# A change to a kernel

A Trainium2 kernel in raw Bass. Each change is traced through the code before it is run; then its result is given, and at the end why.

## The inputs

From the reference program:

~~~python
kernel_name = 'mk_prb_d1_jaxref_r4_e43d69'
_drawn_inputs = setup_inputs
def setup_inputs(seed: int=0):
    np.random.seed(seed)
    _w = jnp.asarray
    def _L0_attn_setup():
        import jax, jax.numpy as jnp
        import numpy as np
        import math
        D_MODEL = 256
        NUM_HEADS = 16
        D_HEAD = D_MODEL // NUM_HEADS
        N_FREQ = D_HEAD // 2 + 1
        COMPRESSION_RATIO = 0.5
        def _spectral_filter(t, mask):
            tf = jnp.fft.rfft(t, axis=-1)
            tf = tf * mask
            return jnp.fft.irfft(tf, n=t.shape[-1], axis=-1).astype(t.dtype)
        key = jax.random.key(seed)
        k_x, k_qkv, k_out, k_b, k_m = jax.random.split(key, 5)
        B, S = (2, 512)
        x = jax.random.normal(k_x, (B, S, D_MODEL), dtype=jnp.float32)
        w_qkv = jax.random.normal(k_qkv, (D_MODEL, 3 * D_MODEL), dtype=jnp.float32) / math.sqrt(D_MODEL)
        w_out = jax.random.normal(k_out, (D_MODEL, D_MODEL), dtype=jnp.float32) / math.sqrt(D_MODEL)
        b_out = jax.random.normal(k_b, (D_MODEL,), dtype=jnp.float32) * 0.01
        init_logit = math.log(COMPRESSION_RATIO / (1.0 - COMPRESSION_RATIO))
        mask_logits = init_logit + 0.1 * jax.random.normal(k_m, (N_FREQ,), dtype=jnp.float32)
        return {'x': x, 'w_qkv': w_qkv, 'w_out': w_out, 'b_out': b_out, 'mask_logits': mask_logits}
    _L0_attn_in = _L0_attn_setup()
    def _L0_ffn_setup():
        import jax, jax.numpy as jnp
        import numpy as np
        import math
        BETA = 0.9
        THRESHOLD = 1.0
        NUM_STEPS = 5
        ALPHA = 2.0
        @jax.custom_vjp
        def spike_fn(u):
            return (u > 0).astype(u.dtype)
        def _spike_fwd(u):
            return (spike_fn(u), u)
        def _spike_bwd(u, g):
            s = jnp.pi / 2.0 * ALPHA * u
            return (g * (ALPHA / 2.0) / (1.0 + s * s),)
        spike_fn.defvjp(_spike_fwd, _spike_bwd)
        key = jax.random.key(seed)
        k1, k2, k3 = jax.random.split(key, 3)
        n_embd = 256
        x = jax.random.normal(k1, (4, 512, n_embd), dtype=jnp.float32)
        W_fc = jax.random.normal(k2, (4 * n_embd, n_embd), dtype=jnp.float32) / math.sqrt(n_embd)
        W_proj = jax.random.normal(k3, (n_embd, 4 * n_embd), dtype=jnp.float32) / math.sqrt(4 * n_embd)
        return {'x': x, 'W_fc': W_fc, 'W_proj': W_proj}
    _L0_ffn_in = _L0_ffn_setup()
    _d = {'L0_attn_x': _L0_attn_in['x'], 'L0_attn_w_qkv': _L0_attn_in['w_qkv'], 'L0_attn_w_out': _L0_attn_in['w_out'], 'L0_attn_b_out': _L0_attn_in['b_out'], 'L0_attn_mask_logits': _L0_attn_in['mask_logits'], 'L0_ffn_W_fc': _L0_ffn_in['W_fc'], 'L0_ffn_W_proj': _L0_ffn_in['W_proj']}
    _x0 = _d['L0_attn_x']
    _d['L0_attn_x'] = jax.random.normal(jax.random.fold_in(jax.random.key(seed), 1), (2, 2048, 256), dtype=_x0.dtype)
    del _x0
    return _d
def setup_inputs(seed=0):
    import zlib
    import numpy as np
    out = dict(_drawn_inputs(seed))
    spreads = {}
    factors = {'L0_attn_b_out': 7.009, 'L0_attn_mask_logits': 35.705}
    for name, (base, spread) in spreads.items():
        noise = np.random.default_rng([zlib.crc32(name.encode()), seed]).standard_normal(out[name].shape)
        drawn = base * np.exp(spread * noise) if base else spread * noise
        out[name] = jnp.asarray(drawn.astype(out[name].dtype))
    for name, factor in factors.items():
        out[name] = (out[name] * factor).astype(out[name].dtype)
    return out
~~~

## The kernel

This version passes the check below. Parts that the changes do not touch are left out, as marked.

~~~python
from contextlib import ExitStack
import numpy as np
import concourse.bass as bass
from concourse import mybir
P = 128
B, S, D = 2, 2048, 256
H, DH = 16, 16
F = 4 * D
NF = DH // 2 + 1
TOK = B * S
KC = D // P
NT = TOK // P
TB = S // P
BLK = 512
NB = TOK // BLK
KT = BLK // P
QB = 2 * H * DH // P
FC = F // P
HALF = S // 2
UNITS = 2 * TB
STEPS = 2 * TB
LEAD = 8
FIRST_MAX = 2 * (UNITS - LEAD)
ALONE = STEPS * (B * H - 1) + LEAD
LAG = 2
PRESETS = 7
WARM = 10
FIRST = 6
PS = 4
QK_BANKS = 2
USES = 3
KEYS = 4 * 16
QUERIES = 4 * 16
SHIFT = 8 * 16
SIDE = 4 * DH
SPIKES = 5
AFTER_COPY = (2, 10, 26)
END_EARLY = [t for t in range(NB) if t % 4 < 3]
END_LATE = [t for t in range(NB) if t % 4 == 3]
END_ORDER = END_EARLY + END_LATE
END_PIECES = (slice(0, 2), slice(2, 3), slice(3, 4))
BETA = 0.9
EPS = 1e-5
SCALE = float(DH) ** -0.5
# ... lines 45 to 47 left out
ALU = mybir.AluOpType
ACT = mybir.ActivationFunctionType
AX = mybir.AxisListType.X
def build(nc, x, wqk, wv, wout, bout, logits, wfc, wproj, dft, eye, out):
    with ExitStack() as ctx:
        def sb(name, shape, dt=F32):
            return ctx.enter_context(nc.sbuf_tensor(name, shape, dt))
        def sem(name):
            return ctx.enter_context(nc.semaphore(name))
        qk_dram = nc.dram_tensor("qk_scratch", [2, H, DH, 2, TOK], F32, kind="Internal").ap()
        xnT = sb("xnT", [P, KC, TOK])
# ... lines 59 to 65 left out
        probs = sb("probs", [P, PS, HALF])
# ... lines 67 to 79 left out
        pmax = sb("pmax", [P, TB, 4])
        half_sb = sb("half_sb", [P, BLK])
        nmax = sb("nmax", [P, 8])
        shift = sb("shift", [P, 32])
        shiftT = sb("shiftT", [P, 32])
        rden = sb("rden", [P, TB // 2])
        stats = sb("stats", [P, KT, 6])
        meanvar = sb("meanvar", [P, KT, 2])
        rstd = sb("rstd", [P, 5, KT])
        carrier = sb("carrier", [P, 2])
        filt = sb("filt", [P, 4])
        x_in = attnT[:, 0, 0:2 * KT * D].rearrange("p (b k d) -> p b k d", b=2, k=KT)
        x_norm = attnT[:, 0, 2 * KT * D:4 * KT * D].rearrange("p (b k d) -> p b k d", b=2, k=KT)
        xb = probs[:, 0:2, :].rearrange("p b (c t) -> p b c t", c=KC)
        hilo = [[t.rearrange("p (c t) -> p c t", c=2) for t in
                 (probs[:, 2, :], probs[:, 3, :], relu_sb[:, :, :].rearrange("p f t -> p (f t)"),
                  hid_sb[:, :, :].rearrange("p f t -> p (f t)"))],
                [attnT[:, 1, w * HALF:(w + 1) * HALF].rearrange("p (c t) -> p c t", c=2) for w in range(QB)]]
        early = counts[:, :, :].bitcast(F32).rearrange("p a b -> p (a b)")
        dft_sb, gated_sb, filter_sb = (early[:, k * P:(k + 1) * P] for k in range(3))
        at = 3 * P
        wqk_raw = early[:, at:at + QB * D].rearrange("p (b d) -> p b d", b=QB)
        at += QB * D
        wqk_sb = early[:, at:at + KC * QB * P].rearrange("p (c e) -> p c e", c=KC)
        at += KC * QB * P
        wv_sb = early[:, at:at + KC * D].rearrange("p (c e) -> p c e", c=KC)
        at += KC * D
        assert at <= NT * D // 2
        ends = [xnT[:, t // 4, (t % 4) * KT * D:(t % 4 + 1) * KT * D].rearrange("p (k d) -> p k d", k=KT) for t in range(NB)]
        ring = ctx.enter_context(nc.psum_tensor("ring", [P, 3, HALF], F32))
        banks = ctx.enter_context(nc.psum_tensor("banks", [P, 2, BLK], F32))
        po, misc = banks[:, 0, :], banks[:, 1, :]
        even_slot, max_slot, odd_slot = (ring[:, k, :] for k in range(3))
        def first_part(n):
            if n < 2 * TB:
                return n % TB // 2, n // TB * 2 + n % 2
            return TB // 2 + (n - 2 * TB) // 2, n % 2
        def late_copy(g):
            return FIRST < g < ALONE and g % STEPS in AFTER_COPY
# ... lines 119 to 129 left out
        def copies_until(g):
            return sum(late_copy(k) for k in range(0, g + 1, 2))
        def score_slot(g):
            return ring[:, places[g - g % 2][1 + g % 2], :]
        def unit_slot(g):
            return ring[:, places[g - g % 2][0], :]
        def unit_of(s):
            turn, at = divmod((s - LEAD) % UNITS, TB)
            return turn * TB // 2 + at % (TB // 2), at // (TB // 2)
# ... lines 139 to 147 left out
        late_in = sem("late_in")
        preset = sem("preset")
        filt_act = sem("filt_act")
        filt_dve = sem("filt_dve")
        filter_done = sem("filter_done")
        filter_taken = sem("filter_taken")
        fold_done = sem("fold_done")
        fold_taken = sem("fold_taken")
        x_landed = [sem(f"x_landed{i}") for i in range(2)]
        first_x = [sem(f"first_x{k}") for k in range(KT)]
        ln_step = sem("ln_step")
        var_ready = sem("var_ready")
        std_ready = sem("std_ready")
        ln_done = sem("ln_done")
        tr_done = sem("tr_done")
        xb_ready = sem("xb_ready")
        xnt_copied = sem("xnt_copied")
        qk_ready = sem("qk_ready")
        hi_ready = sem("hi_ready")
        lo_done = sem("lo_done")
        stored = [[sem(f"stored{i}_{k}") for k in range(2)] for i in range(QB)]
        v_ready = sem("v_ready")
        v_taken = sem("v_taken")
        keys_in = [[sem(f"keys_in{b}_{piece}") for piece in range(2)] for b in range(B)]
        queries_in = [[sem(f"queries_in{b}_{piece}") for piece in range(2)] for b in range(B)]
        halved = sem("halved")
# ... lines 174 to 206 left out
        end_out = sem("end_out")
        x_blocks = x.rearrange("b (n k p) d -> (b n) p k d", k=KT, p=P)
        out_blocks = out.rearrange("b (n k p) d -> (b n) p k d", k=KT, p=P)
        def use(i, k):
            return USES * i + 2 + k
        DOWN, UP_A, UP_B = range(USES)
        def end_place(t, k):
            return proj_end[(t + (t == NB - 1 and k == KT - 1)) % 3]
        def qk_psum(t, w):
            return mx[:, w - QK_BANKS, :] if t < 5 and w >= QK_BANKS else banks[:, w % QK_BANKS, :]
        block = ctx.enter_context(nc.Block())
        @block.sync
        def _(sp):
            for k in range(KT):
                sp.dma_start(x_in[:, 0, k, :], x_blocks[0][:, k, :]).then_inc(first_x[k], 16)
            sp.dma_start(ident[:], eye).then_inc(ident_in, 16)
            sp.dma_start(wqk_raw, wqk).then_inc(wqk_in, 16)
            sp.dma_start(wv_sb, wv.rearrange("(c p) e -> p c e", p=P)).then_inc(wv_in, 16)
            sp.dma_start(x_in[:, 1], x_blocks[1]).then_inc(x_landed[1], 16)
            def store_block(t):
                for w in range(QB):
                    g = w % 2
                    sp.wait_ge(lo_done, QB * t + w + 1 + QK_BANKS)
                    for part in range(2):
                        dst = qk_dram[w // 2, g * 8:(g + 1) * 8, :, part, t * BLK:(t + 1) * BLK].rearrange("h d t -> (h d) t")
                        sp.dma_start(dst, hilo[t % 2][w][:, part, :]).then_inc(stored[w][t % 2], 16)
            def load_keys(h, b, piece):
                cols, tok = (slice(at + piece * HALF, at + (piece + 1) * HALF) for at in (0, b * S))
                keys = qk_dram[1, h, :, :, tok].rearrange("d r t -> (d r) t")
                for group in range(4):
                    sp.dma_start(kst[b][group * 2 * DH:(group + 1) * 2 * DH, cols].bitcast(F32),
                                 keys).then_inc(keys_in[b][piece], 16)
            def load_queries(h, b, piece):
                cols, tok = (slice(at + piece * HALF, at + (piece + 1) * HALF) for at in (0, b * S))
                for side in range(2):
                    for part in range(2):
                        r = side * SIDE + part * 2 * DH
                        queries = qk_dram[0, h, :, part:part + 1, tok].broadcast_to([DH, 2, HALF])
                        sp.dma_start(qst[b][r:r + 2 * DH, cols].bitcast(F32), queries).then_inc(queries_in[b][piece], 16)
            def store_shift(n, half):
                sp.wait_ge(shift_turned, n + 1)
                cols = slice(half * HALF, (half + 1) * HALF)
                for side in range(2):
                    dst = shift_rows[side * SIDE:side * SIDE + 2, cols].rearrange("r (t j q) -> r t j q", j=4, q=32)
                    for j in range(4):
                        sp.dma_start(dst[:, :, j, :].bitcast(F32), shiftT[32 * j:32 * j + 16, :]).then_inc(shift_in, 16)
            def move_output(i, half):
                n, h, b = 2 * i + half, i // 2, i % 2
                sp.wait_ge(out_turned, n + 1)
                row, col = h * DH % P, b * S + half * HALF
                dst = attnT[row:row + DH, h * DH // P, col:col + HALF].rearrange("e (t j q) -> e t j q", j=4, q=32)
                for j in range(4):
                    src = o_turned[half][32 * j:32 * j + DH, :].rearrange("e (t q) -> e t q", q=32)
                    sp.dma_start(dst[:, :, j, :], src).then_inc(out_moved[b][half], 16)
            def wait_stored(times):
                for w in range(QB):
                    for k in range(2):
                        sp.wait_ge(stored[w][k], 32 * times)
            for t in range(NB):
# ... lines 266 to 273 left out
                if t == NB - 2:
                    sp.wait_ge(preset, PRESETS)
                    store_shift(0, 0)
            for piece in range(2):
# ... lines 278 to 314 left out
            for t in range(NB):
                for part in ((slice(0, KT),) if t < NB - 1 else END_PIECES):
                    sp.wait_ge(end_sum, t + 1 + (END_PIECES.index(part) if t == NB - 1 else 0))
                    sp.dma_start(out_blocks[t][:, part, :], ends[t][:, part, :]).then_inc(end_out, 16)
            sp.wait_ge(end_out, 16 * (NB - 1 + len(END_PIECES)))
        @block.gpsimd
        def _(pool):
            pool.memset(lif[:, 4, :], 0.0).then_inc(preset, 1)
            for i in range(2):
                pool.wait_ge(preset, 1 + 2 * i)
                pool.memset(vst[i][:, :, DH:DH + 1], 1.0).then_inc(preset, 1)
                pool.wait_ge(preset, 2 + 2 * i)
                pool.memset(vst[i][:, :, DH + 1:32], 0.0).then_inc(preset, 1)
            pool.wait_ge(preset, 5)
            pool.memset(ones[:, :].bitcast(F32), 1.0).then_inc(preset, 1)
            pool.wait_ge(preset, 6)
            pool.memset(shift_rows[:, :].bitcast(F32), 0.0).then_inc(preset, 1)
            pool.sem_inc(tr_done, 2)
            pool.sem_inc(xnt_copied, 2)
            pool.sem_inc(lo_done, QK_BANKS)
            pool.sem_inc(mx_taken, 2)
            pool.sem_inc(exp_done, 2)
            pool.sem_inc(pv_done, PS)
            pool.sem_inc(squared, 2)
            for free in (v_taken, lif_done):
                pool.sem_inc(free, 1)
            with pool.Fori(0, NB // 2) as n:
                for p in range(2):
                    t = 2 * n + p
                    pool.wait_ge(xb_ready, t + 1)
                    pool.tensor_copy(xnT[:, :, bass.ds(t * BLK, BLK)], xb[:, p]).then_inc(xnt_copied, 1)
            def stage_v(h, b, after):
                pool.wait_ge(pv_done, after)
                pool.tensor_copy(vst[b][:, :, 0:DH],
                                 v_all[:, b * TB:(b + 1) * TB, bass.ds(h * DH, DH)]).then_inc(vst_ready, 1)
            pool.wait_ge(v_taken, NB + 1)
            stage_v(0, 0, PS)
            mem, decayed, upd, acc, zeros, *spks = (lif[:, k, :] for k in range(7))
            LIF_LINKS = 4 * (SPIKES - 1) + 2
            def square(tile, part, k):
                c = slice(part * FC // 2, (part + 1) * FC // 2)
                pool.wait_ge(misc_taken, use(tile - 1, k) + 1)
                pool.tensor_tensor(hid_sb[:, c], relu_sb[:, c], relu_sb[:, c], ALU.mult).then_inc(squared, 1)
            square(0, 0, UP_A)
            def head(h, b, last=False):
                i = 2 * h + b
                if not last:
                    stage_v(h + b, 1 - b, STEPS * i + PS)
                square(i, 1, UP_B)
# ... lines 364 to 366 left out
                pool.tensor_scalar(spks[0], y_sb[:], 1.0, None, ALU.is_gt)
                pool.tensor_scalar(decayed, y_sb[:], BETA, None, ALU.mult).then_inc(lif_step, 1)
                for step in range(1, SPIKES):
                    pool.wait_ge(lif_step, n + 1)
# ... lines 371 to 375 left out
                    pool.tensor_scalar(spks[step % 2], mem, 1.0, None, ALU.is_gt)
                    pool.tensor_scalar(decayed, mem, BETA, None, ALU.mult).then_inc(lif_step, 1)
                    n += 4
                pool.wait_ge(lif_step, n + 1)
                pool.tensor_tensor(acc, acc, spks[(SPIKES - 1) % 2], ALU.add).then_inc(lif_step, 1)
                pool.wait_ge(lif_step, n + 2)
                pool.tensor_tensor(carrier[:, 1:2], zeros[:, 0:1], zeros[:, 0:1], ALU.add)
                pool.tensor_copy(counts[:, bass.ds(i, 1), :].rearrange("p a d -> p (a d)"), acc).then_inc(lif_done, 1)
                if not last:
                    square(i + 1, 0, UP_A)
            for h in range(H - 1):
# ... lines 387 to 390 left out
        @block.scalar
        def _(act):
            act.dma_start(filt[:, 0:1], logits).then_inc(logits_in, 16)
            act.dma_start(dft_sb, dft).then_inc(dft_in, 16)
            act.wait_ge(logits_in, 16)
            act.activation(filt[:, 1:2], filt[:, 0:1], ACT.Exp, scale=-1.0).then_inc(filt_act, 1)
            def deviation(t):
                act.wait_ge(var_ready, t + 1)
                act.activation(rstd[:, 1, :], rstd[:, 0, :], ACT.Sqrt).then_inc(std_ready, 1)
            def take_transposed(t, p):
                act.wait_ge(tr_done, t + 1 + 2)
                act.wait_ge(xnt_copied, t + 1)
                act.activation(xb[:, p], even_slot.rearrange("p (c e) -> p c e", c=KC),
                               ACT.Copy).then_inc(xb_ready, 1)
            def load_x(t):
                act.wait_ge(ln_done, t - 1)
                act.dma_start(x_in[:, t % 2], x_blocks[t]).then_inc(x_landed[t % 2], 16)
            def take_high(t, w):
                act.wait_ge(qk_ready, QB * t + w + 1)
                if t > 1:
                    act.wait_ge(stored[w][t % 2], 32 * (t // 2))
                act.activation(hilo[t % 2][w][:, 0, :].bitcast(F32R), qk_psum(t, w), ACT.Copy).then_inc(hi_ready, 1)
            def take_v(t):
                act.wait_ge(v_ready, t + 1)
                act.activation(v_all[:, bass.ds(t * KT, KT), :], odd_slot.rearrange("p (k d) -> p k d", k=KT),
                               ACT.Copy).then_inc(v_taken, 1)
            deviation(0)
            act.wait_ge(filter_done, 1)
            act.activation(filter_sb, odd_slot[:, 0:P], ACT.Copy).then_inc(filter_taken, 1)
            take_transposed(0, 0)
            act.wait_ge(fold_done, 1)
            act.activation(wqk_sb, max_slot.rearrange("p (c e) -> p c e", c=KC), ACT.Copy).then_inc(fold_taken, 1)
            load_x(2)
            deviation(1)
            for t in range(NB):
                for w in range(QB):
                    take_high(t, w)
                    if w == 0 and t < NB - 3:
                        load_x(t + 3)
                    if t == 4 and w == 1:
                        deviation(6)
                if t < NB - 1:
                    take_transposed(t + 1, (t + 1) % 2)
                if t < 4:
                    deviation(t + 2)
                if t == 4:
                    deviation(7)
                    act.activation(filt[:, 1:2], filt[:, 0:1], ACT.Exp)
                take_v(t)
            def exponentials(g, s):
                act.wait_ge(score_ready, g + 1)
                act.wait_ge(pv_done, g + 1)
                act.activation(probs[:, s % PS, :], score_slot(g), ACT.Exp, scale=SCALE).then_inc(exp_done, 1)
            def take_half(p):
                act.wait_ge(half_ready, p + 1)
                act.wait_ge(half_max, p)
                act.activation(half_sb[:], unit_slot(2 * p)[:, BLK:2 * BLK], ACT.Copy).then_inc(half_taken, 1)
            def take_up(tile, part, k):
                act.wait_ge(misc_full, use(tile - 1, k) + 1)
                act.wait_ge(squared, 2 * tile + part + 1)
                act.activation(relu_sb[:, part * FC // 2:(part + 1) * FC // 2, :],
                               misc.rearrange("p (f t) -> p f t", f=FC // 2), ACT.Relu).then_inc(misc_taken, 1)
            def head(h, b, last=False):
                i = 2 * h + b
                for s in range(FIRST, STEPS + FIRST):
                    if s % 2 == 0 and (s < LEAD or not last):
                        take_half((STEPS * i + s) // 2)
                    if s == 9:
                        take_up(i, 1, UP_B)
                    if s == 25:
                        act.wait_ge(misc_full, use(i, DOWN) + 1)
                        act.wait_ge(lif_done, i + 1)
                        act.activation(y_sb[:], misc[:, 0:D], ACT.Copy).then_inc(misc_taken, 1)
                    if s == 33 and not last:
                        take_up(i + 1, 0, UP_A)
                    if s < STEPS or not last:
                        exponentials(STEPS * i + s, s)
            act.wait_ge(xnt_copied, NB + 2)
            for s in range(FIRST):
                if s % 2 == 0:
                    take_half(s // 2)
                if s in (2, 3):
                    act.wait_ge(stored[s - 2][0], 32 * (NB // 2))
                if s == 1:
                    for w in (2, 3):
                        act.wait_ge(stored[w][0], 32 * (NB // 2))
                    take_up(0, 0, UP_A)
# ... lines 478 to 484 left out
        def _(pe):
            def transpose_block(t, p):
                pe.wait_ge(ln_done, t + 1)
                for c in range(KC):
                    for k in range(KT):
                        mm = pe.transpose(even_slot[:, c * BLK + k * P:c * BLK + (k + 1) * P],
                                          x_norm[:, p, k, c * P:(c + 1) * P], ident[:])
                mm.then_inc(tr_done, 1)
            def make_filter():
                pe.wait_ge(filt_dve, 3)
                pe.matmul(odd_slot[:, 0:P], dft_sb, gated_sb, start=True, stop=True).then_inc(filter_done, 1)
            def fold_filter(w):
                pe.wait_ge(filter_taken, 1)
                pe.wait_ge(wqk_in, 16)
                for c in range(KC):
                    mm = pe.matmul(max_slot[:, c * BLK + w * P:c * BLK + (w + 1) * P],
                                   wqk_raw[:, w, c * P:(c + 1) * P], filter_sb,
                                   start=True, stop=True)
                if w == QB - 1:
                    mm.then_inc(fold_done, 1)
            def first_max(n):
                (tile, chunk), c = first_part(n), n % 2
                pe.wait_ge(mx_taken, n + 1)
                if n < 2:
                    pe.wait_ge(lo_done, QB * 4 + QK_BANKS + n + 1 + QK_BANKS)
                if n in (0, TB):
                    pe.wait_ge(keys_in[0][n // TB], KEYS)
                if n in (0, 2 * TB):
                    pe.wait_ge(queries_in[0][n // (2 * TB)], QUERIES)
                pe.matmul(mx[:, c, :], qst[0][:, tile * P:(tile + 1) * P], kst[0][:, chunk * BLK:(chunk + 1) * BLK],
                          start=True, stop=True).then_inc(mx_ready, 1)
            def project_qk(t, p, n=None):
                pe.wait_ge(xb_ready, t + 1)
                for w in range(QB):
                    pe.wait_ge(lo_done, QB * t + w + 1 if t > 5 or (t == 5 and w >= QK_BANKS) else
                               max(QB * (t - 1) + w + 1, 0) + QK_BANKS)
                    for c in range(KC):
                        mm = pe.matmul(qk_psum(t, w), wqk_sb[:, c, w * P:(w + 1) * P], xb[:, p, c, :],
                                       start=(c == 0), stop=(c == KC - 1))
                        if c == KC - 1:
                            mm.then_inc(qk_ready, 1)
                        if n is not None:
                            first_max(n + 2 * w + c)
            def project_v(t, p, n=None, tiles=range(KT)):
                pe.wait_ge(v_taken, t + 1)
                for k in tiles:
                    for c in range(KC):
                        mm = pe.matmul(odd_slot[:, k * D:(k + 1) * D], xb[:, p, c, k * P:(k + 1) * P], wv_sb[:, c, :],
                                       start=(c == 0), stop=(c == KC - 1))
                        if k == KT - 1 and c == KC - 1:
                            mm.then_inc(v_ready, 1)
                        if n is not None:
                            first_max(n + 2 * k + c)
            def next_transpose(t, p):
                pe.wait_ge(xb_ready, t)
                transpose_block(t, p)
            pe.wait_ge(preset, 1)
            for n in range(WARM):
                pe.matmul(max_slot[:, 0:D], lif[:, 4, 0:P], lif[:, 4, :], start=True, stop=True)
            make_filter()
            for w in range(QB // 2):
                fold_filter(w)
            pe.wait_ge(ident_in, 16)
            transpose_block(0, 0)
            for w in range(QB // 2, QB):
                fold_filter(w)
            pe.wait_ge(wv_in, 16)
            pe.wait_ge(xb_ready, 1)
            project_v(0, 0, tiles=range(KT // 2))
            pe.wait_ge(fold_taken, 1)
            for t in range(NB):
                project_qk(t, t % 2, TB * (t - 5) if t > 4 else None)
                if t < NB - 1:
                    next_transpose(t + 1, (t + 1) % 2)
                project_v(t, t % 2, TB * (t - 5) + 8 if t > 4 else None, range(KT) if t else range(KT // 2, KT))
            def rows_of(side):
                return slice(side * SIDE, (side + 1) * SIDE)
            def maximum(g, s, b, c, side):
                (tile, part), rows = unit_of(s), rows_of(side)
                key = (2 * part + c) * BLK
                return pe.matmul(unit_slot(g)[:, c * BLK:(c + 1) * BLK], qst[b][rows, tile * P:(tile + 1) * P],
                                 kst[b][rows, key:key + BLK], start=True, stop=True)
            def scores(g, s, b, side, c):
                half, kt = s // TB, s % TB
                q = half * HALF + c * BLK
                pe.matmul(score_slot(g)[:, c * BLK:(c + 1) * BLK], kst[b][rows_of(side), kt * P:(kt + 1) * P],
                          qst[b][rows_of(side), q:q + BLK], start=True, stop=False)
            def shifted(g, s, side, c):
                q = s // TB * HALF + c * BLK
                mm = pe.matmul(score_slot(g)[:, c * BLK:(c + 1) * BLK], ones[rows_of(side), :],
                               shift_rows[rows_of(side), q:q + BLK], start=False, stop=True)
                if c == 1:
                    mm.then_inc(score_ready, 1)
            def times_v(g, s, b):
                half, kt = s // TB, s % TB
                quarters = probs[:, s % PS, :].rearrange("p (t j q) -> p j t q", j=4, q=32)
                pe.wait_ge(exp_done, g + 1 + 2)
                for j in range(4):
                    mm = pe.matmul(po[32 * j:32 * (j + 1), half * D:(half + 1) * D], vst[b][:, kt, :],
                                   quarters[:, j], start=(kt == 0), stop=(kt == TB - 1))
                mm.then_inc(pv_done, 1)
            def taken(g):
                return FIRST_MAX + 2 + g + 1
            def score_free(x):
# ... lines 589 to 602 left out
                else:
                    pe.wait_ge(exp_done, x + 2)
            def pair(h, b, s, last=False, share=None):
                i = 2 * h + b
                g = STEPS * i + s
# ... lines 608 to 612 left out
                if ahead:
# ... lines 614 to 623 left out
                    if share:
                        share(1, 0)
                    maximum(g, s, mb, 1, 0 if share else 1).then_inc(half_ready, 1)
                    if share:
                        share(1, 1)
                if scored:
                    if s % STEPS == 0:
                        pe.wait_ge(shift_in, SHIFT * (2 * i + (3 if s else 1)))
                    if s == TB:
                        pe.wait_ge(shift_in, SHIFT * (2 * i + 2))
# ... lines 634 to 663 left out
                if ahead:
# ... lines 665 to 668 left out
                    if late_copy(g + 2):
                        mm.then_inc(odd_ready, 1)
                    if share:
                        share(0, 1)
# ... lines 673 to 680 left out
            def up(tile, f, side, c):
                return pe.matmul(misc[:, (f % 4) * P:(f % 4 + 1) * P], wfc_sb[rows_of(side), c, f * P:(f + 1) * P],
                                 xnT[rows_of(side), c, tile * P:(tile + 1) * P],
                                 start=(side == 1 and c == 0), stop=(side == 0 and c == KC - 1))
            def down(f, side):
                return pe.matmul(misc[:, 0:D], hid_sb[rows_of(side), f, :], wproj_sb[rows_of(side), f, :],
                                 start=(f == 0 and side == 1), stop=(f == FC - 1 and side == 0))
            def share_of(i, last):
                def share(s, side, c):
# ... lines 690 to 698 left out
                    if s <= 8:
                        mm = up(i, 3 + s // 2, side, c)
                        if ends and s in (0, 8):
                            mm.then_inc(misc_full, 1)
                    if s == 10 and opens:
                        pe.wait_ge(misc_taken, use(i, DOWN))
# ... lines 705 to 709 left out
                    if 10 <= s <= 24 and c == 0:
                        mm = down((s - 10) // 2, side)
                        if side == 0 and s == 24:
                            mm.then_inc(misc_full, 1)
                    if s == 26 and opens:
                        pe.wait_ge(misc_taken, use(i, UP_A))
                    if s == 34 and opens:
                        pe.wait_ge(misc_taken, use(i, UP_B))
                    if s >= 26:
                        mm = up(i + 1, (s - 26) // 2, side, c)
                        if ends and s == 32:
                            mm.then_inc(misc_full, 1)
                    if side == 1 and c == (0 if 10 <= s <= 24 else 1):
                        mm.then_inc(upper_share, 1)
                return share
            def head(h, b, last=False):
                share = share_of(2 * h + b, last)
                for s in range(FIRST, STEPS + FIRST, 2):
                    pair(h, b, s, last, (lambda side, c: share(s, side, c)) if s <= 24 or not last else None)
            def up_whole(tile, f):
                for c in range(KC):
                    mm = pe.matmul(misc[:, (f % 4) * P:(f % 4 + 1) * P], wfc_sb[:, c, f * P:(f + 1) * P],
                                   xnT[:, c, tile * P:(tile + 1) * P], start=(c == 0), stop=(c == KC - 1))
                return mm
            pe.wait_ge(wfc_in, 16)
            pe.wait_ge(xnt_copied, NB + 2)
            pe.wait_ge(lo_done, QB * NB + QK_BANKS)
            for f in range(3):
                up_whole(0, f)
            first_share = share_of(0, False)
            for s in range(0, FIRST, 2):
                pair(0, 0, s, share=lambda side, c: first_share(s, side, c))
            for h in range(H - 1):
                for b in range(B):
                    head(h, b)
# ... lines 745 to 747 left out
            for t in range(NB):
                pe.wait_ge(out_moved[t * BLK // S][t * BLK % S // HALF], 64 * H)
                if t >= 3:
                    pe.wait_ge(end_sum, t - 2)
                for k in range(KT):
                    tok = t * BLK + k * P
                    if t == NB - 1 and k == KT - 1:
                        pe.wait_ge(end_sum, t - 1)
                    for c in range(KC):
                        mm = pe.matmul(end_place(t, k)[:, k, :], attnT[:, c, tok:tok + P], wout_sb[:, c, :],
                                       start=(c == 0), stop=(c == KC - 1))
                    if t == NB - 1 and k + 1 in [part.stop for part in END_PIECES[:-1]]:
                        mm.then_inc(end_proj, 1)
                mm.then_inc(end_proj, 1)
        @block.vector
        def _(dve):
            LN_LINKS = 7
            def block_stats(t):
                base, p = LN_LINKS * t, t % 2
                if t:
                    dve.wait_ge(x_landed[p], 16 * (t // 2 + p))
                for k in range(KT):
                    if t == 0:
                        dve.wait_ge(first_x[k], 16)
                    last = dve.bn_stats(stats[:, k, :], x_in[:, p, k, :])
                last.then_inc(ln_step, 1)
                dve.wait_ge(ln_step, base + 1)
                dve.memset(carrier[:, 0:1], 0.0)
                for k in range(KT):
                    last = dve.bn_aggr(meanvar[:, k, :], stats[:, k, :])
                last.then_inc(ln_step, 1)
                dve.wait_ge(ln_step, base + 2)
                dve.tensor_scalar(rstd[:, 0, :], meanvar[:, :, 1], EPS, None, ALU.add).then_inc(var_ready, 1)
            def block_rstd(t):
                base = LN_LINKS * t
                dve.wait_ge(std_ready, t + 1)
                dve.reciprocal(rstd[:, 2, :], rstd[:, 1, :]).then_inc(ln_step, 1)
                dve.wait_ge(ln_step, base + 3)
                dve.tensor_tensor(rstd[:, 3, :], rstd[:, 2, :], rstd[:, 2, :], ALU.mult).then_inc(ln_step, 1)
                dve.wait_ge(ln_step, base + 4)
                dve.tensor_tensor(rstd[:, 4, :], rstd[:, 3, :], rstd[:, 0, :], ALU.mult).then_inc(ln_step, 1)
                dve.wait_ge(ln_step, base + 5)
                dve.tensor_scalar(rstd[:, 3, :], rstd[:, 4, :], -0.5, 1.5, ALU.mult, ALU.add).then_inc(ln_step, 1)
                dve.wait_ge(ln_step, base + 6)
                dve.tensor_tensor(rstd[:, 4, :], rstd[:, 3, :], rstd[:, 2, :], ALU.mult).then_inc(ln_step, 1)
            def block_scale(t):
                p = t % 2
                dve.wait_ge(ln_step, LN_LINKS * t + 7)
                dve.wait_ge(tr_done, t + 1)
                for k in range(KT):
                    last = dve.tensor_scalar(x_norm[:, p, k, :], x_in[:, p, k, :], meanvar[:, k, 0:1],
                                             rstd[:, 4, k:k + 1], ALU.subtract, ALU.mult)
                last.then_inc(ln_done, 1)
            def normalise(t):
                block_stats(t)
                block_rstd(t)
                block_scale(t)
            def gate_filter():
                dve.wait_ge(filt_act, 1)
                dve.tensor_scalar(filt[:, 2:3], filt[:, 1:2], 1.0, None, ALU.add).then_inc(filt_dve, 1)
                dve.wait_ge(filt_dve, 1)
                dve.reciprocal(filt[:, 3:4], filt[:, 2:3]).then_inc(filt_dve, 1)
                dve.wait_ge(filt_dve, 2)
                dve.wait_ge(dft_in, 16)
                dve.tensor_scalar(gated_sb, dft_sb, filt[:, 3:4], None, ALU.mult).then_inc(filt_dve, 1)
            def first_max(n):
                tile, chunk = first_part(n)
                dve.wait_ge(mx_ready, n + 1)
                dve.tensor_reduce(pmax[:, tile, chunk:chunk + 1], mx[:, n % 2, :], AX, ALU.max).then_inc(mx_taken, 1)
            def even_max(g, s):
                tile, part = unit_of(s)
                dve.wait_ge(mx_ready, FIRST_MAX + g + 1)
                dve.tensor_reduce(pmax[:, tile, 2 * part:2 * part + 1], unit_slot(g)[:, 0:BLK], AX,
                                  ALU.max).then_inc(mx_taken, 1)
            def even_half(g, s):
                tile, part = unit_of(s)
                dve.wait_ge(half_taken, g // 2 + 1)
                dve.tensor_reduce(pmax[:, tile, 2 * part + 1:2 * part + 2], half_sb[:], AX, ALU.max).then_inc(half_max, 1)
# ... lines 826 to 838 left out
            def halve(n, part, chunks):
                dve.wait_ge(mx_taken, chunks + 2)
                dve.tensor_scalar(part, part, 0.5, None, ALU.mult).then_inc(halved, 1)
            def low_part(t, w):
                dve.wait_ge(hi_ready, QB * t + w + 1)
                dve.tensor_tensor(hilo[t % 2][w][:, 1, :].bitcast(F32R), qk_psum(t, w), hilo[t % 2][w][:, 0, :],
                                  ALU.subtract).then_inc(lo_done, 1)
            def split_shift(link, n, half, chunks=None):
                if link == 0:
                    dve.wait_ge(mx_taken, chunks + 2)
# ... lines 849 to 894 left out
            def take_output(h, b, half):
                n = 2 * (2 * h + b) + half
                dve.wait_ge(pv_done, (n + 1) * TB + PS)
                dve.transpose(o_sb[:, half, :, :].rearrange("p t e -> p (t e)"),
                              po[:, half * D:(half + 1) * D]).then_inc(po_taken, 1)
            def weigh_output(n):
                dve.wait_ge(po_taken, n + 1)
                dve.reciprocal(rden[:], o_sb[:, n % 2, :, DH]).then_inc(den_ready, 1)
            def scale_output(n):
                dve.wait_ge(den_ready, n + 1)
                dve.tensor_tensor(o_scaled[:, :, 0:DH], o_sb[:, n % 2, :, 0:DH],
                                  rden[:, :].rearrange("p (t a) -> p t a", a=1).broadcast_to([P, TB // 2, DH]),
                                  ALU.mult).then_inc(normalised, 1)
            def turn_output(n):
                dve.wait_ge(normalised, n + 1)
                if n >= 2:
                    past = n // 2 - 1
                    dve.wait_ge(out_moved[past % 2][n % 2], 64 * (past // 2 + 1))
                else:
                    dve.wait_ge(o_blank, 1)
                dve.transpose(o_turned[n % 2][:], o_scaled[:, :, :].rearrange("p t e -> p (t e)")).then_inc(out_turned, 1)
            def end_bias_of(t):
                dve.wait_ge(end_x[t], 16)
                dve.tensor_tensor(ends[t], ends[t], bout_sb[:, :].rearrange("p (k d) -> p k d", k=1).broadcast_to([P, KT, D]),
                                  ALU.add).then_inc(end_bias, 1)
            def end_base_of(t):
                dve.wait_ge(end_bias, END_ORDER.index(t) + 1)
                dve.wait_ge(lif_done, min(4 * t + 5, NT + 1))
                dve.scalar_tensor_tensor(out=ends[t], in0=counts[:, t * KT:(t + 1) * KT, :], scalar=1.0 / SPIKES,
                                         in1=ends[t], op0=ALU.mult, op1=ALU.add).then_inc(end_base, 1)
# ... lines 925 to 979 left out
            for t in range(NB):
# ... lines 981 to 983 left out
                for part in ((slice(0, KT),) if t < NB - 1 else END_PIECES):
                    dve.wait_ge(end_proj, t + 1 + (END_PIECES.index(part) if t == NB - 1 else 0))
                    dve.tensor_tensor(ends[t][:, part, :], end_place(t, part.start)[:, part, :], ends[t][:, part, :],
                                      ALU.add).then_inc(end_sum, 1)
FREQS = list(range(NF)) + list(range(1, DH // 2))
def real_dft():
    e = np.arange(DH)
    rows = np.zeros((DH, DH))
    for r, f in enumerate(FREQS):
        weight = (1.0 if f in (0, DH // 2) else 2.0) / DH
        wave = np.cos if r < NF else np.sin
        rows[r] = np.sqrt(weight) * wave(2 * np.pi * f * e / DH)
    full = np.zeros((P, P), np.float32)
    for g in range(P // DH):
        full[g * DH:(g + 1) * DH, g * DH:(g + 1) * DH] = rows
    return full
def kernel(L0_attn_x, L0_attn_w_qkv, L0_attn_w_out, L0_attn_b_out, L0_attn_mask_logits, L0_ffn_W_fc, L0_ffn_W_proj):
# ... lines 1001 to 1018 left out
    args = {
        name: nc.dram_tensor(name, a.shape, mybir.dt.from_np(a.dtype), kind="ExternalInput").ap()
        for name, a in arrays.items()
    }
    out = nc.dram_tensor("out", (B, S, D), F32, kind="ExternalOutput").ap()
# ... lines 1024 to 1027 left out
~~~

## The check

Each version is built for the chip and then run in the instruction-level simulator with its race detector on. The run must end, and the outputs must be finite and agree with the reference within bounds. A version can fail by a data race, a semaphore race, a deadlock, NaN or inf, wrong values, a read of memory that it has not written, or a refusal by the build. The simulator fills memory that was never written with NaN and refuses most reads of bytes that still belong to an earlier tile.

## Change 1, to the kernel above

~~~diff
--- before.py
+++ after.py
@@ -28,6 +28,8 @@
 FIRST = 6
 PS = 4
 QK_BANKS = 2
+TURNED = range(1, 6)
+MOVES = (0, 2, 3, 3)
 USES = 3
 KEYS = 4 * 16
 QUERIES = 4 * 16
@@ -90,7 +92,7 @@
         filt = sb("filt", [P, 4])
         x_in = attnT[:, 0, 0:2 * KT * D].rearrange("p (b k d) -> p b k d", b=2, k=KT)
         x_norm = attnT[:, 0, 2 * KT * D:4 * KT * D].rearrange("p (b k d) -> p b k d", b=2, k=KT)
-        xb = probs[:, 0:2, :].rearrange("p b (c t) -> p b c t", c=KC)
+        xt = probs[:, 0:2, :].rearrange("p b (k d) -> p b k d", k=KT)
         hilo = [[t.rearrange("p (c t) -> p c t", c=2) for t in
                  (probs[:, 2, :], probs[:, 3, :], relu_sb[:, :, :].rearrange("p f t -> p (f t)"),
                   hid_sb[:, :, :].rearrange("p f t -> p (f t)"))],
@@ -160,8 +162,10 @@
         std_ready = sem("std_ready")
         ln_done = sem("ln_done")
         tr_done = sem("tr_done")
-        xb_ready = sem("xb_ready")
-        xnt_copied = sem("xnt_copied")
+        xnt_ready = sem("xnt_ready")
+        turned = sem("turned")
+        moved_act = sem("moved_act")
+        moved_pool = sem("moved_pool")
         qk_ready = sem("qk_ready")
         hi_ready = sem("hi_ready")
         lo_done = sem("lo_done")
@@ -214,6 +218,15 @@
             return proj_end[(t + (t == NB - 1 and k == KT - 1)) % 3]
         def qk_psum(t, w):
             return mx[:, w - QK_BANKS, :] if t < 5 and w >= QK_BANKS else banks[:, w % QK_BANKS, :]
+        def moves(t):
+            for a in range(4):
+                for q in range(4):
+                    src = xt[32 * a:32 * (a + 1), t % 2, :, :].rearrange("p k (c q j) -> p q k c j", q=4, j=32)[:, q]
+                    dst = xnT[32 * q:32 * (q + 1), :, t * BLK:(t + 1) * BLK].rearrange(
+                        "p c (k a j) -> p a k c j", k=KT, j=32)[:, a]
+                    yield dst, src
+        def through_pe(t):
+            return sum(n not in TURNED for n in range(t + 1))
         block = ctx.enter_context(nc.Block())
         @block.sync
         def _(sp):
@@ -329,8 +342,6 @@
             pool.memset(ones[:, :].bitcast(F32), 1.0).then_inc(preset, 1)
             pool.wait_ge(preset, 6)
             pool.memset(shift_rows[:, :].bitcast(F32), 0.0).then_inc(preset, 1)
-            pool.sem_inc(tr_done, 2)
-            pool.sem_inc(xnt_copied, 2)
             pool.sem_inc(lo_done, QK_BANKS)
             pool.sem_inc(mx_taken, 2)
             pool.sem_inc(exp_done, 2)
@@ -338,11 +349,11 @@
             pool.sem_inc(squared, 2)
             for free in (v_taken, lif_done):
                 pool.sem_inc(free, 1)
-            with pool.Fori(0, NB // 2) as n:
-                for p in range(2):
-                    t = 2 * n + p
-                    pool.wait_ge(xb_ready, t + 1)
-                    pool.tensor_copy(xnT[:, :, bass.ds(t * BLK, BLK)], xb[:, p]).then_inc(xnt_copied, 1)
+            for t in TURNED:
+                pool.wait_ge(turned, t)
+                for dst, src in list(moves(t))[8:]:
+                    move = pool.tensor_copy(dst, src)
+                move.then_inc(moved_pool, 1)
             def stage_v(h, b, after):
                 pool.wait_ge(pv_done, after)
                 pool.tensor_copy(vst[b][:, :, 0:DH],
@@ -397,11 +408,17 @@
             def deviation(t):
                 act.wait_ge(var_ready, t + 1)
                 act.activation(rstd[:, 1, :], rstd[:, 0, :], ACT.Sqrt).then_inc(std_ready, 1)
-            def take_transposed(t, p):
-                act.wait_ge(tr_done, t + 1 + 2)
-                act.wait_ge(xnt_copied, t + 1)
-                act.activation(xb[:, p], even_slot.rearrange("p (c e) -> p c e", c=KC),
-                               ACT.Copy).then_inc(xb_ready, 1)
+            def take_transposed(t):
+                act.wait_ge(tr_done, through_pe(t))
+                act.activation(xnT[:, :, t * BLK:(t + 1) * BLK], even_slot.rearrange("p (c e) -> p c e", c=KC),
+                               ACT.Copy).then_inc(xnt_ready, 1)
+            def move_turned(t, w):
+                act.wait_ge(turned, t)
+                at = sum(MOVES[:w])
+                for n, (dst, src) in enumerate(list(moves(t))[at:at + MOVES[w]]):
+                    move = act.activation(dst, src, ACT.Copy)
+                if w == QB - 1:
+                    move.then_inc(moved_act, 1)
             def load_x(t):
                 act.wait_ge(ln_done, t - 1)
                 act.dma_start(x_in[:, t % 2], x_blocks[t]).then_inc(x_landed[t % 2], 16)
@@ -417,7 +434,7 @@
             deviation(0)
             act.wait_ge(filter_done, 1)
             act.activation(filter_sb, odd_slot[:, 0:P], ACT.Copy).then_inc(filter_taken, 1)
-            take_transposed(0, 0)
+            take_transposed(0)
             act.wait_ge(fold_done, 1)
             act.activation(wqk_sb, max_slot.rearrange("p (c e) -> p c e", c=KC), ACT.Copy).then_inc(fold_taken, 1)
             load_x(2)
@@ -429,8 +446,10 @@
                         load_x(t + 3)
                     if t == 4 and w == 1:
                         deviation(6)
-                if t < NB - 1:
-                    take_transposed(t + 1, (t + 1) % 2)
+                    if t + 1 in TURNED and MOVES[w]:
+                        move_turned(t + 1, w)
+                if t < NB - 1 and t + 1 not in TURNED:
+                    take_transposed(t + 1)
                 if t < 4:
                     deviation(t + 2)
                 if t == 4:
@@ -465,7 +484,7 @@
                         take_up(i + 1, 0, UP_A)
                     if s < STEPS or not last:
                         exponentials(STEPS * i + s, s)
-            act.wait_ge(xnt_copied, NB + 2)
+            act.wait_ge(moved_pool, len(TURNED))
             for s in range(FIRST):
                 if s % 2 == 0:
                     take_half(s // 2)
@@ -513,30 +532,36 @@
                     pe.wait_ge(queries_in[0][n // (2 * TB)], QUERIES)
                 pe.matmul(mx[:, c, :], qst[0][:, tile * P:(tile + 1) * P], kst[0][:, chunk * BLK:(chunk + 1) * BLK],
                           start=True, stop=True).then_inc(mx_ready, 1)
-            def project_qk(t, p, n=None):
-                pe.wait_ge(xb_ready, t + 1)
+            def project_qk(t, n=None):
+                if t in TURNED:
+                    pe.wait_ge(moved_act, t)
+                    pe.wait_ge(moved_pool, t)
+                else:
+                    pe.wait_ge(xnt_ready, through_pe(t))
                 for w in range(QB):
                     pe.wait_ge(lo_done, QB * t + w + 1 if t > 5 or (t == 5 and w >= QK_BANKS) else
                                max(QB * (t - 1) + w + 1, 0) + QK_BANKS)
                     for c in range(KC):
-                        mm = pe.matmul(qk_psum(t, w), wqk_sb[:, c, w * P:(w + 1) * P], xb[:, p, c, :],
+                        mm = pe.matmul(qk_psum(t, w), wqk_sb[:, c, w * P:(w + 1) * P],
+                                       xnT[:, c, t * BLK:(t + 1) * BLK],
                                        start=(c == 0), stop=(c == KC - 1))
                         if c == KC - 1:
                             mm.then_inc(qk_ready, 1)
                         if n is not None:
                             first_max(n + 2 * w + c)
-            def project_v(t, p, n=None, tiles=range(KT)):
+            def project_v(t, n=None, tiles=range(KT)):
                 pe.wait_ge(v_taken, t + 1)
                 for k in tiles:
                     for c in range(KC):
-                        mm = pe.matmul(odd_slot[:, k * D:(k + 1) * D], xb[:, p, c, k * P:(k + 1) * P], wv_sb[:, c, :],
+                        mm = pe.matmul(odd_slot[:, k * D:(k + 1) * D], xnT[:, c, t * BLK + k * P:t * BLK + (k + 1) * P],
+                                       wv_sb[:, c, :],
                                        start=(c == 0), stop=(c == KC - 1))
                         if k == KT - 1 and c == KC - 1:
                             mm.then_inc(v_ready, 1)
                         if n is not None:
                             first_max(n + 2 * k + c)
             def next_transpose(t, p):
-                pe.wait_ge(xb_ready, t)
+                pe.wait_ge(xnt_ready, through_pe(t) - 1)
                 transpose_block(t, p)
             pe.wait_ge(preset, 1)
             for n in range(WARM):
@@ -549,14 +574,14 @@
             for w in range(QB // 2, QB):
                 fold_filter(w)
             pe.wait_ge(wv_in, 16)
-            pe.wait_ge(xb_ready, 1)
-            project_v(0, 0, tiles=range(KT // 2))
+            pe.wait_ge(xnt_ready, 1)
+            project_v(0, tiles=range(KT // 2))
             pe.wait_ge(fold_taken, 1)
             for t in range(NB):
-                project_qk(t, t % 2, TB * (t - 5) if t > 4 else None)
-                if t < NB - 1:
+                project_qk(t, TB * (t - 5) if t > 4 else None)
+                if t < NB - 1 and t + 1 not in TURNED:
                     next_transpose(t + 1, (t + 1) % 2)
-                project_v(t, t % 2, TB * (t - 5) + 8 if t > 4 else None, range(KT) if t else range(KT // 2, KT))
+                project_v(t, TB * (t - 5) + 8 if t > 4 else None, range(KT) if t else range(KT // 2, KT))
             def rows_of(side):
                 return slice(side * SIDE, (side + 1) * SIDE)
             def maximum(g, s, b, c, side):
@@ -732,7 +757,6 @@
                                    xnT[:, c, tile * P:(tile + 1) * P], start=(c == 0), stop=(c == KC - 1))
                 return mm
             pe.wait_ge(wfc_in, 16)
-            pe.wait_ge(xnt_copied, NB + 2)
             pe.wait_ge(lo_done, QB * NB + QK_BANKS)
             for f in range(3):
                 up_whole(0, f)
@@ -793,15 +817,27 @@
             def block_scale(t):
                 p = t % 2
                 dve.wait_ge(ln_step, LN_LINKS * t + 7)
-                dve.wait_ge(tr_done, t + 1)
+                if t - 2 in TURNED:
+                    dve.wait_ge(turned, t - 2)
+                elif t >= 2:
+                    dve.wait_ge(tr_done, through_pe(t - 2))
                 for k in range(KT):
                     last = dve.tensor_scalar(x_norm[:, p, k, :], x_in[:, p, k, :], meanvar[:, k, 0:1],
                                              rstd[:, 4, k:k + 1], ALU.subtract, ALU.mult)
                 last.then_inc(ln_done, 1)
+            def turn_block(t):
+                dve.wait_ge(ln_done, t + 1)
+                if t - 2 in TURNED:
+                    dve.wait_ge(moved_act, t - 2)
+                    dve.wait_ge(moved_pool, t - 2)
+                dve.transpose(xt[:, t % 2].rearrange("p k d -> p (k d)"),
+                              x_norm[:, t % 2].rearrange("p k d -> p (k d)")).then_inc(turned, 1)
             def normalise(t):
                 block_stats(t)
                 block_rstd(t)
                 block_scale(t)
+                if t in TURNED:
+                    turn_block(t)
             def gate_filter():
                 dve.wait_ge(filt_act, 1)
                 dve.tensor_scalar(filt[:, 2:3], filt[:, 1:2], 1.0, None, ALU.add).then_inc(filt_dve, 1)
~~~

### Trace

1. Hunks in order.
- Constants: `TURNED = range(1, 6)`, `MOVES = (0, 2, 3, 3)`.
- `xb` becomes `xt`, same bytes `probs[:, 0:2, :]`, viewed [P, 2, KT, D].
- Semaphores `xb_ready`, `xnt_copied` go; `xnt_ready`, `turned`, `moved_act`, `moved_pool` come.
- New `moves(t)` (16 copies `xt` to `xnT`) and `through_pe(t)`.
- Pool: presets of `tr_done` and `xnt_copied` go; the `Fori` copy is replaced by moves 8 to 15.
- ACT: `take_transposed` writes `xnT` directly; `move_turned` does moves 0 to 7; the wait before the exponentials becomes `moved_pool >= 5`.
- PE: `project_qk`, `project_v` read `xnT`; PE transposes only blocks 0, 6, 7; the `xnt_copied` wait before `up_whole` goes.
- DVE: new waits in `block_scale`; `turn_block` transposes `x_norm` into `xt`; `normalise` calls it.

2. Counts. `through_pe` gives 1 for t = 0 to 5, 2 for t = 6, 3 for t = 7. `tr_done` starts at 0 and gets 1, 2, 3 from blocks 0, 6, 7, matching `take_transposed`. `xnt_ready` gets 1, 2, 3 likewise. `next_transpose(6)` waits `xnt_ready >= 1` and `next_transpose(7)` waits `>= 2`, so `even_slot` is read out before each overwrite. `moved_act` and `moved_pool` get one increment per block 1 to 5, so the value t means block t. `MOVES` sums to 8: offsets 0, 2, 5 for w = 1, 2, 3, and Pool takes 8 to 15. All 16 are covered.

3. Layout. The Trainium skill, VectorE: DVE Perf Modes, states that the DVE transpose works on independent 32×32 blocks. So `xt[32a+j, k, c*128+32q+i]` holds token 32a+i, feature c*128+32q+j. The move sends it to `xnT[32q+j, c, t*BLK + k*128 + 32a + i]`, which is the right place. Source free dims after `[:, q]` are k=4, c=2, j=32; the destination after `[:, a]` has a = 512/(4·32) = 4 and the same k, c, j. Shapes agree. The transpose is [128, 1024], both dims multiples of 32.

4. Operand legality. Twelve of the 16 moves have a ≠ q, so input and output start in different quadrants. ACT takes a = 0, 1 and Pool a = 2, 3, each with 32 partitions starting at 0, 32, 64 or 96. The Trainium skill, GPSIMD Engine Reference, says core k owns partitions 16k to 16k+15 for ordinary compute, which raises the question of a Pool copy from partitions 64–95 into 0–31. Whether the build accepts it, the Trainium skill does not say. This stays an open risk with no printed line deciding it.

5. Does `turned` reach 5? It is incremented only in `turn_block`, and the only call in the diff is in `normalise`. The DVE main program, lines 849 to 894 and 925 to 979, is left out and the diff has no hunk there; its calls cannot be read. The printed ACT program constrains it. At t = 4, w = 1 ACT runs `deviation(6)`, which waits `var_ready >= 7`, so `block_stats(6)` must come first. At w = 3 come the last moves of block 5.

6. Run ACT and DVE together. ACT before the loop: `deviation(0)`, `deviation(1)`. At t = 0: `take_high(0,0..3)`, with `move_turned(1, w)` waiting `turned >= 1`. That needs `turn_block(1)` after `deviation(1)`, already issued. `take_high(0, w)` needs `project_qk(0)`, whose `lo_done` wait is max(w−3, 0)+2 = 2, the preset. `deviation(2)` follows the w loop. `turn_block(3)` waits `moved_act >= 1`, set at t = 0, w = 3. `project_qk(1)` waits `lo_done >= w+3`, that is `low_part(0, w)`. At t = 3: `move_turned(4)` needs `turned >= 4`, from `deviation(4)` at the end of t = 2; `deviation(5)` closes t = 3. At t = 4: `move_turned(5)` needs `turned >= 5`, from `deviation(5)`. `block_scale(6)` waits `turned >= 4`, `block_scale(7)` waits `turned >= 5`. No cycle shows on the printed lines, provided blocks 1 to 5 pass through `normalise`. The irregular `deviation(6)` and `deviation(7)` placement and the range ending at 5 fit a program in which only the late blocks call the three parts separately, but the lines are unseen.

7. Loads. `load_x(t+3)` at w = 0 waits `ln_done >= t+2`, that is `block_scale(t+1)`, needing `deviation(t+1)` from the previous trip. This is unchanged and meets no new wait.

8. `x_norm` reuse. `block_scale(2)` overwrites slot 0 after `tr_done >= 1`, the PE read of block 0. `block_scale(3..7)` waits `turned >= t−2`, the DVE read of that slot. `turn_block(t)` waits `ln_done >= t+1` for its own input. Both directions are ordered by semaphores.

9. `xt` reuse. Slot 1 is first written by `turn_block(1)`, slot 0 by `turn_block(2)`, each before its reads through `turned >= t`. Blocks 3, 4, 5 wait for both `moved_act` and `moved_pool` at t−2. The increment rides only the last copy of each batch. The Trainium skill, TensorE: Matmul & The Clock Gate, gives ScalarE a strict FIFO queue; the Pool queue is FIFO per core only. Pool's last move is a = 3, q = 3, on partitions 96–127, while earlier moves in the batch touch other cores' partitions. On silicon that may be a weak point. For the race detector it depends on whether an increment covers earlier instructions of the same engine; `block_scale` and Pool's `lif_step` pairs lean on that rule, though over the same partitions. This is a possible fault, not a demonstrated one.

10. `xnT` writes and reads. ACT writes destinations with a = 0, 1, Pool a = 2, 3: columns 32a to 32a+31 of each 128, disjoint. PE reads block t after both semaphores reach t, or `xnt_ready >= through_pe(t)`. `project_v(t)` follows `project_qk(t)` on the same sequencer, after those waits; the early `project_v(0)` waits `xnt_ready >= 1`. `up_whole` follows `project_qk(7)`, whose wait `xnt_ready >= 3` and the earlier waits cover all eight blocks, so the removed wait is replaced.

11. `probs` slots 0 and 1 become exponential outputs. Readers of `xt`: Pool, covered by `moved_pool >= 5`; ACT's own moves, the last of which increments `moved_act`, waited on by `project_qk(5)`, upstream of `qk_ready` and `score_ready` that ACT waits on. PE no longer reads these bytes. The DVE writes precede through `turned`.

12. Neighbours and PSUM. Pool reaches `v_taken >= 9` after block 5's moves, earlier than before. `even_slot` is used less; `next_transpose(6)` sits after `project_qk(5)` as before. Semaphores grow by two, SBUF not at all. Values reaching `xnT` are exact fp32 copies, so the numbers do not change.

13. Weighing. No printed line yields a certain fault. The possible ones rank: a refusal or mishandling of the cross-quadrant copies (step 4); a deadlock on `turned` if the unseen DVE program bypasses `normalise` for a block in 1 to 5 (steps 5, 6); a race report on Pool's batch (step 9). The riskiest new access is the overwrite of `xt` by `turn_block`, closed by `dve.wait_ge(moved_act, t - 2)` and `dve.wait_ge(moved_pool, t - 2)`. The forecast is a pass.

Verdict before the run: it passes the check (chance of passing: 66 in 100).

### Result

The version failed with a data race.

~~~text
RaceCondition: Serialization hazard (Pool instruction with Q7 core 2 writing SBUF partitions 32-47 then Pool instruction with Q7 core 0 writing SBUF partitions 32-47): the earlier instruction is Pool instruction #11 and engine Pool is only synchronized with Pool instructions through #10 when the current instruction issues; two Q7 cores both reading, or both writing, the same 16 SBUF partitions at the same time can corrupt data and hang the Pool engine (seen on trn2 hardware). Make the Pool engine wait for the earlier instruction's completion before it issues the current one.
Earlier instruction:
I-1736 :  PL Memset wait:S[preset]>=6 out=[dt.float32@shift_rows_set:[[2048, 128], [1, 2048]]] mode=Const constant=0  update:S[preset]++1
Current instruction:
I-1746 :  PL TensorCopy out=[dt.float32@xnT_set+262720:[[8192, 32], [128, 4], [4096, 2], [1, 32]]] in=[dt.float32@probs_set+263200:[[4096, 32], [128, 8], [1, 32]]] 
~~~

## Trying a fix

The message pairs the memset of `shift_rows` (Pool instruction #11) with a move into `xnT`; Pool is synchronized only through #10. The memset spans 128 partitions, so core 2 writes 32-47. The move's output offset 262720 is 32 × 8192 + 576: block 1, a = 2, q = 1. Its cores count from start partition 32, so core 0 writes 32-47. The a = 2, q = 0 move keeps cores 0 and 1 on partitions 0-31. Change 1's `pool.tensor_copy(dst, src)` loop set it off: nothing there waits for the seventh `preset`. A repair must make Pool wait for it, once, before the loop. Among the moves core 0 or 1 keeps the same groups; `stage_v` is covered by `v_taken`, downstream of `moved_pool`.

~~~diff
--- before.py
+++ after.py
@@ -350,4 +350,5 @@
             for free in (v_taken, lif_done):
                 pool.sem_inc(free, 1)
+            pool.wait_ge(preset, PRESETS)
             for t in TURNED:
                 pool.wait_ge(turned, t)
~~~

`PRESETS` is 7 and Pool's printed memsets raise `preset` exactly seven times, so the wait ends after the `shift_rows` memset completes and adds no cycle. Later full-width Pool work follows `v_taken >= 9`, which PE reaches only past `moved_pool >= 5`. The remaining risk is a second fault hidden behind this one, such as a deadlock on `turned` in the left-out DVE program; the printed order makes that less likely than a pass. Chance of passing: 83 in 100.

The patched version passed the check.

The pass confirms that one wait on `preset` removes the reported pair, and that the moves run with one `moved_pool` increment per block; the patched version was not run on a chip. The patch cures the fault. It gives up only the overlap of the `shift_rows` memset with the first moves; every move and its split between ACT and Pool stay. The wait need not stand before the loop: the first move keeps the memset's cores, so a wait between the first move and the second would also do. It is ACT's `take_v(7)`, not PE, that brings `v_taken` to 9; its wait for `v_ready` puts it behind PE's wait for `moved_pool >= 5`.

## Why change 1 failed

The rule comes from the message: two Q7 cores must not both write, or both read, the same 16 partitions at once, even in different tensors. The one wait between the two instructions, `pool.wait_ge(turned, t)`, follows DVE's work and does not cover the memset. Before the change, the copy from `xb[:, p]` spanned all 128 partitions, as the memset does, so each core kept its own 16 and needed no such wait.

The message reports corruption and hangs on trn2. The Trainium skill, GPSIMD Engine Reference, agrees that consecutive Pool instructions are no barrier.

The trace in hindsight. Step 12 looked at Pool's neighbours and noted only "Pool reaches `v_taken >= 9` after block 5's moves". No step set the instruction before the copies, the `shift_rows` memset, against them.

Step 4 saw that 32-partition copies change quadrant, but asked only "Whether the build accepts it". Step 9 recalled that Pool is FIFO per core only, then left it as "a possible fault, not a demonstrated one", and step 13 ranked it last. Neither asked about Pool instructions that share partitions but no bytes; step 10's "disjoint" columns are true of ACT against Pool, but settle nothing under the message's rule.

Step 9's "other cores' partitions" takes the core from the partition number. That fixed map, used in step 4 as well, is false for these copies: the cores are counted from the operand's start partition, so 16k to 16k+15 holds only for start 0. Each Pool move spans 32 partitions and so runs on cores 0 and 1, each keeping to its own groups of 16. Step 9's suspect, one increment for eight copies, is not the fault: the patched version keeps it and passes.

Step 13 named the overwrite of `xt` as "the riskiest new access" and forecast a pass; the run failed at a Pool copy's write into `xnT` instead. The deadlock on `turned` that steps 5 and 6 left open does not occur in the patched version. Step 7's "meets no new wait" is false as well: from block 3 on, the `block_scale` calls that the loads depend on gain a wait on `turned`. That wait is not the fault. The counts in steps 2 and 4 hold.

To carry over. When a change gives Pool an instruction over a partition sub-range, or one whose output starts at another partition than its input, check for a completion wait between it and each Pool instruction that may still run beside it, wherever two different cores would both read, or both write, the same 16 partitions, even where the tensors differ.
